# A change to a kernel

A Trainium2 kernel in raw Bass. Each change is traced through the code before it is run; then its result is given, and at the end why.

## The inputs

From the reference program:

~~~python
kernel_name = 'mk_metaformer_d2_conv_nchw2048_r4_c9b098'
~~~

The reference program's inputs, by name, type and shape:

~~~text
x: float32 [16, 512, 16, 12]
L0_conv_A: float32 [512, 512]
L0_conv_W1_t: float32 [8192, 10]
L0_conv_W2_t: float32 [10, 8192]
L0_conv_W1_c: float32 [6144, 10]
L0_conv_W2_c: float32 [10, 6144]
L0_conv_W1_s: float32 [192, 10]
L0_conv_W2_s: float32 [10, 192]
L0_conv_W_gcn: float32 [16, 16]
L0_conv_tcn_w: float32 [16, 16, 1, 3]
L0_conv_tcn_b: float32 [16]
L0_conv_res_w: float32 [16, 16, 1, 1]
L0_conv_res_b: float32 [16]
L0_conv_ln_g: float32 [16]
L0_conv_ln_b: float32 [16]
L0_ffn_Wr: float32 [8, 512]
L0_ffn_Wg: float32 [8, 352, 512]
L0_ffn_Wu: float32 [8, 352, 512]
L0_ffn_Wd: float32 [8, 512, 352]
L1_conv_A: float32 [512, 512]
L1_conv_W1_t: float32 [8192, 10]
L1_conv_W2_t: float32 [10, 8192]
L1_conv_W1_c: float32 [6144, 10]
L1_conv_W2_c: float32 [10, 6144]
L1_conv_W1_s: float32 [192, 10]
L1_conv_W2_s: float32 [10, 192]
L1_conv_W_gcn: float32 [16, 16]
L1_conv_tcn_w: float32 [16, 16, 1, 3]
L1_conv_tcn_b: float32 [16]
L1_conv_res_w: float32 [16, 16, 1, 1]
L1_conv_res_b: float32 [16]
L1_conv_ln_g: float32 [16]
L1_conv_ln_b: float32 [16]
L1_ffn_w_up: float32 [1024, 512]
L1_ffn_w_down: float32 [512, 1024]
~~~

## The kernel

This version passes the check below. Parts that the changes do not touch are left out, as marked.

~~~python
from contextlib import ExitStack
import numpy as np
import concourse.bass as bass
from concourse import mybir
F32 = mybir.dt.float32
F32R = mybir.dt.float32r
BF16 = mybir.dt.bfloat16
I32 = mybir.dt.int32
U32 = mybir.dt.uint32
ALU = mybir.AluOpType
ACT = mybir.ActivationFunctionType
AX = mybir.AxisListType.X
B, N, C, T = 16, 512, 16, 12
CT = C * T
O = 16
# ... lines 16 to 20 left out
P = 128
NK = N // P
HALF = CT // 2
TH = T // 2
TILES = B * 2
HB = B // 2
E = 8
INNER = 352
TOKENS = B * CT
# ... lines 30 to 43 left out
LEAD = 8
def ready(n):
    return n + 1 + LEAD
def free(n, depth):
    return n + 1 + LEAD - depth
def dma_ready(i):
    return (i + 2) * 16
def dma_free(i):
    return (i + 1) * 16
class Chain:
    def __init__(self, eng, sem):
        self.eng, self.sem, self.base, self.k = eng, sem, 0, 0
    def begin(self, base):
        self.base, self.k = base, 0
    def __call__(self, ins):
        self.k += 1
        ins.then_inc(self.sem, 1)
        self.eng.wait_ge(self.sem, self.base + self.k)
class Semaphores:
    def __init__(self, nc):
        self.nc, self.live, self.ctx = nc, [], ExitStack()
    def __call__(self, phase, names):
        out = []
        for n in names.split():
            base, _, count = n.partition("*")
            made = [self.ctx.enter_context(self.nc.semaphore(f"{phase}_{base}_{i}")) for i in range(int(count or 1))]
# ... lines 70 to 72 left out
    def clear(self):
        with self.nc.Block() as block:
            @block.sync
            def _(sp):
                for sem in self.live:
                    sp.sem_clear(sem)
        self.ctx.close()
        self.live = []
def load_consts(nc, s, d, y_slots):
    with ExitStack() as ctx:
        (loaded,) = s.sems("consts", "loaded")
        with nc.Block() as block:
            @block.sync
            def _(sp):
                pairs = [
                    (s.ident[:, :], d["k_ident"]), (s.tmask[:, :, :, :], d["k_tmask"]),
                    (s.foldc[:, :], d["k_foldc"]), (s.foldt[:, :, :], d["k_foldt"]),
                    (s.maskc[:, :], d["k_maskc"]), (s.maskt[:, :], d["k_maskt"]),
                    (s.wr[:, :, :], d["Wr"].rearrange("(k p) e -> p k e", p=P)),
# ... lines 92 to 94 left out
                for dst, src in pairs:
                    sp.dma_start(dst, src).then_inc(loaded, 16)
                sp.wait_ge(loaded, 16 * len(pairs))
            @block.vector
            def _(dve):
                nc.vector.memset(s.mhalf[:, :], -0.5)
                nc.vector.memset(s.c15[:, :, :], 1.5)
                nc.vector.memset(s.ones[:, :], 1.0)
def conv_loads(eng, s, d, L, loaded):
    p = lambda n: d[f"L{L}_conv_{n}"]
    wgT, tw, rwT, bias2 = staged(s)
    loads = [
# ... lines 107 to 114 left out
        (s.xnT0[HALF:HALF + 1, :, :], d["k_ones"]), (s.xnT1[HALF:HALF + 1, :, :], d["k_ones"]),
    ]
    assert len(loads) == CONV_LOADS
    for dst, src in loads:
        eng.dma_start(dst, src).then_inc(loaded, 16)
# ... lines 120 to 123 left out
def conv_weights(nc, s, L, loaded):
    with ExitStack() as ctx:
# ... lines 126 to 131 left out
        with nc.psum_tensor(f"w{L}_ps", [P, 2, 512], F32) as ps, nc.Block() as block:
            @block.vector
            def _(dve):
# ... lines 135 to 140 left out
                nc.vector.tensor_copy(lhs_i.rearrange("p (t c) -> p t c", t=T),
                                      s.ident[0:C, 0:C].unsqueeze(1).to_broadcast([C, T, C])).then_inc(replicas_done, 1)
                step(nc.vector.tensor_tensor(bias2[:, 0:O], bias2[:, 0:O], bias2[:, O:2 * O], ALU.add))
# ... lines 144 to 147 left out
                for h in range(2):
                    rows = lambda x, n: x.unsqueeze(1).to_broadcast([HALF, n, O])
# ... lines 150 to 152 left out
                    step(nc.vector.tensor_tensor(mix, rows(ps[0:HALF, h, 0:O], T), mask(0), ALU.mult))
                    for dt in (1, 2):
                        step(nc.vector.tensor_tensor(tm, rows(ps[0:HALF, h, O * dt:O * dt + O], T),
                                                     mask(dt), ALU.mult))
                        step(nc.vector.tensor_tensor(mix, mix, tm, ALU.add))
                    step(nc.vector.tensor_tensor(
                        s.res[0:HALF, h, :].rearrange("p (t o) -> p t o", o=O),
                        rows(ps[0:HALF, h, 64:64 + O], TH), own_time(s, O), ALU.mult))
            @block.tensor
            def _(pe):
                pe.wait_ge(replicas_done, 2)
                for h in range(2):
                    cols = slice(HALF * h, HALF * h + HALF)
                    nc.tensor.matmul(ps[0:HALF, h, 0:3 * O], lhs_g[:, cols], tw, start=True, stop=True)
                    last = nc.tensor.matmul(ps[0:HALF, h, 64:64 + O], lhs_i[:, cols], rwT, start=True, stop=True)
                last.then_inc(mix_done, 1)
def own_time(s, n):
    return s.tmask[:, 0, 1, 0:TH].unsqueeze(2).to_broadcast([HALF, TH, n])
def turns(eng, turn):
    turn(-2, 0, -1, second=False, third=False)
    turn(-1, 1, -1, third=False)
    with eng.Fori(0, B // 2 - 1) as i:
        turn(i * 2, 0, i)
        turn(i * 2 + 1, 1, i)
    turn(B - 2, 0, B // 2 - 1, first=False)
    turn(B - 1, 1, B // 2 - 1, first=False, second=False)
STAT_STEPS = 4
def node_stats(nc, s, step, q, eps):
    even, odd = s.bst[0:HALF, :, 1:3], s.bst[0:HALF, :, 4:6]
    nc.vector.tensor_tensor(s.mv[0:HALF, q, :, :], even, odd, ALU.add)
    step(nc.vector.tensor_tensor(s.dm[0:HALF, :], s.bst[0:HALF, :, 1], s.bst[0:HALF, :, 4], ALU.subtract))
    step(nc.vector.scalar_tensor_tensor(out=s.dm[0:HALF, :], in0=s.dm[0:HALF, :], scalar=0.25,
                                        in1=s.dm[0:HALF, :], op0=ALU.mult, op1=ALU.mult))
    step(nc.vector.scalar_tensor_tensor(out=s.dm[0:HALF, :], in0=s.mv[0:HALF, q, :, 1], scalar=1.0 / N,
                                        in1=s.dm[0:HALF, :], op0=ALU.mult, op1=ALU.add))
    return nc.vector.tensor_scalar(s.vt[0:HALF, q, :], s.dm[0:HALF, :], eps, None, ALU.add)
def minus_mean(nc, s, dve, rstd_done, shift_done, b, q):
# ... lines 190 to 323 stand in the diff
    w = s.wc if chan else s.wt
    scale = 1.0 / float(np.sqrt(np.float32(N * X)))
    xa = s.shared[:, 0:B * NK * CT].rearrange("p (b k x w) -> p b k x w", b=B, k=NK, w=W)
    mask = s.maskc if chan else s.maskt
    with ExitStack() as ctx:
        (proj_done, proj_sb, chosen, uv_done, score_done, chain_done, expd, probs, turned, turned_sb, folded) = s.sems(
            tag,
            "proj_done proj_sb chosen uv_done score_done chain_done expd probs turned turned_sb folded")
        psp = ctx.enter_context(nc.psum_tensor(f"{tag}_psp", [P, 512], F32))
        pss = [ctx.enter_context(nc.psum_tensor(f"{tag}_pss{g}", [P, 512], F32)) for g in range(2)]
        pst = [ctx.enter_context(nc.psum_tensor(f"{tag}_pst{g}", [P, 512], F32)) for g in range(2)]
        psf = [ctx.enter_context(nc.psum_tensor(f"{tag}_psf{g}", [P, 512], F32)) for g in range(2)]
        part = s.z0[:, :, :].rearrange("p k x -> p (k x)")[:, 0:n_all]
        fold = (lambda h: s.foldc[:, :]) if chan else (lambda h: s.foldt[0:n_half, h, :])
        halves = range(1) if chan else range(2)
        with nc.Block() as block:
            @block.tensor
            def _(pe):
                for x in range(X):
                    for k in range(NK):
                        last = nc.tensor.matmul(psp[PROJ * k:PROJ * k + PROJ, 0:n_all], w[:, k, x, :],
                                                xa[:, :, k, x, :],
                                                start=(x == 0), stop=(x == X - 1))
                last.then_inc(proj_done, 1)
                pe.wait_ge(proj_sb, 1)
                for g in range(2):
                    nc.tensor.matmul(psf[g][0:RANK, 0:n_all], s.choose[:, g, :], part,
                                     start=True, stop=True).then_inc(chosen, 1)
                pe.wait_ge(uv_done, 2)
                for g in range(2):
# ... lines 354 to 356 left out
                for g in range(2):
                    pe.wait_ge(probs, g + 1)
                    if chan:
                        nc.tensor.transpose(pst[g][0:n_half, 0:n_half], s.sp[0:n_half, g, 0:n_half],
                                            s.ident[0:n_half, 0:n_half]).then_inc(turned, 1)
# ... lines 362 to 370 left out
            def _(act):
                act.wait_ge(proj_done, 1)
                nc.scalar.activation(part, psp[:, 0:n_all], ACT.Copy).then_inc(proj_sb, 1)
                act.wait_ge(chosen, 1)
                nc.scalar.activation(s.su[0:RANK, 0:n_all], psf[0][0:RANK, 0:n_all], ACT.Copy).then_inc(uv_done, 1)
                for g in range(2):
                    act.wait_ge(chain_done, 2 * g + 2)
                    nc.scalar.activation(s.sp[0:n_half, g, 0:n_half], s.st[0:n_half, g, 0:n_half], ACT.Exp,
                                         bias=s.sm[0:n_half, g:g + 1],
                                         accum_out=s.sl[0:n_half, g:g + 1]).then_inc(expd, 1)
            @block.vector
            def _(dve):
# ... lines 383 to 385 left out
                for g in range(2):
                    dve.wait_ge(score_done, g + 1)
                    step(nc.vector.scalar_tensor_tensor(out=s.st[0:n_half, g, 0:n_half], in0=pss[g][0:n_half, 0:n_half],
                                                        scalar=scale, in1=mask[0:n_half, 0:n_half],
                                                        op0=ALU.mult, op1=ALU.add))
# ... lines 391 to 410 left out
def mix_channels(nc, s, tag, xn_rows):
    with ExitStack() as ctx:
# ... lines 413 to 415 left out
        xnT, big = [s.xnT0, s.xnT1, s.raw0, s.raw1], [s.k0, s.k1]
        psm = [ctx.enter_context(nc.psum_tensor(f"{tag}_ps{q}", [P, 2, 512], F32)) for q in range(2)]
        with nc.Block() as block:
            @block.sync
            def _(sp):
                for z in range(4):
                    sp.sem_inc(xn_in[z], 16)
                with sp.Fori(0, B // 4) as i:
                    for z in range(4):
                        sp.wait_ge(mixed, free(i * 4 + z, 4))
                        sp.dma_start(xnT[z][0:HALF, :, :], xn_rows[i * 4 + z]).then_inc(xn_in[z], 16)
            @block.vector
            def _(dve):
                dve.sem_inc(big_done, LEAD)
# ... lines 430 to 440 left out
            def _(pe):
                pe.sem_inc(mixed, LEAD)
# ... lines 443 to 455 left out
            def _(act):
                act.sem_inc(out_done, LEAD)
                with act.Fori(0, B // 4) as i:
                    for z in range(4):
                        b = i * 4 + z
                        act.wait_ge(mixed, ready(b))
                        nc.scalar.activation(
                            s.shared[:, bass.ds(b * (NK * CT), NK * CT)].rearrange("p (a x) -> p a x", a=2),
                            psm[z % 2][:, :, 0:2 * CT], ACT.Copy).then_inc(out_done, 1)
CENTRE_STEPS, NORM_STEPS = 3, 6
def graph_conv(nc, s, tag, xn_rows, x_in, x_out, prefetch=None):
    with ExitStack() as ctx:
        (xn_in, xr_in, sent, kron_done, kw_done, kw_sb, uv_done, uv_high, uv_sb, z_done, z_sb,
         score_done, nmax_done, expd, probs, probs_turned, probs_turned_sb, y_done, relu_done, stats_done,
         recip_done, sq_done,
         guess_done, newton_done, rstd_done, scaled, out_done, base_done, gained) = s.sems(
# ... lines 472 to 476 left out
        xnT, xr, kron, kw = [s.xnT0, s.xnT1], [s.xr0, s.xr1], [s.k0, s.k1], [s.kw0, s.kw1]
# ... lines 478 to 485 left out
        flat = lambda t: t[:, :, :].rearrange("p k t -> p (k t)")
        lanes = lambda t: flat(t).unsqueeze(2).to_broadcast([P, NK * T, O])
        gain = lambda t: t[:, :].unsqueeze(1).to_broadcast([P, T, O])
        with nc.Block() as block:
            @block.sync
            def _(sp):
                for q in range(2):
                    sp.sem_inc(xn_in[q], 16)
                    sp.sem_inc(xr_in[q], 16)
                    sp.sem_inc(sent[q], 16)
                def load(b, q):
                    sp.wait_ge(y_done, free(b, 2))
                    sp.dma_start(xnT[q][0:HALF, :, :], xn_rows[b]).then_inc(xn_in[q], 16)
# ... lines 499 to 501 left out
                def store(b, q):
                    sp.wait_ge(out_done, ready(b))
                    sp.dma_start(x_out[b], y[q][:, :, :]).then_inc(sent[q], 16)
# ... lines 505 to 521 left out
                for q in range(2):
                    sp.wait_ge(sent[q], dma_ready(B // 2 - 1))
# ... lines 524 to 535 left out
            def _(pe):
                for sem in (kw_done, uv_done, z_done, score_done, probs_turned, y_done):
                    pe.sem_inc(sem, LEAD)
# ... lines 539 to 619 left out
            def _(dve):
                for sem in (kron_done, uv_sb, nmax_done, probs, guess_done, scaled, out_done):
                    dve.sem_inc(sem, LEAD)
# ... lines 623 to 648 left out
                def split_uv(b, q):
                    dve.wait_ge(uv_high, ready(b))
                    dve.wait_ge(score_done, (b - 2) * NK + NK + LEAD)
# ... lines 652 to 664 left out
                def variance(b, q):
# ... lines 666 to 673 left out
                    nc.vector.tensor_scalar(s.rstd[:, :, :].bitcast(I32), s.guess[:, :, :], -1.0,
                                            float(0x5F3759DF), ALU.mult, ALU.add).then_inc(guess_done, 1)
                    assert step.k == NORM_STEPS
                def divide(b, q):
                    dve.wait_ge(rstd_done, ready(b))
                    nc.vector.tensor_tensor(oct_(dv[q]), oct_(dv[q]), lanes(s.rstd),
                                            ALU.mult).then_inc(scaled, 1)
                def residual(b, q, i):
                    dve.wait_ge(gained, ready(b))
                    dve.wait_ge(base_done, ready(b))
                    dve.wait_ge(sent[q], dma_free(i))
                    nc.vector.tensor_tensor(y[q][:, :, :], dv[q][:, :, :], xr[q][:, :, :], ALU.add).then_inc(out_done, 1)
# ... lines 686 to 715 left out
            def _(pool):
                pool.sem_inc(base_done, LEAD)
                pool.sem_inc(gained, LEAD)
                pool.sem_inc(rstd_done, LEAD)
                chain = Chain(pool, newton_done)
                with pool.Fori(0, B // 2) as i:
                    for q in range(2):
# ... lines 723 to 738 left out
                        last.then_inc(rstd_done, 1)
# ... lines 740 to 745 left out
            def _(act):
                for sem in (kw_sb, uv_high, z_sb, expd, probs_turned_sb, relu_done, sq_done):
                    act.sem_inc(sem, LEAD)
                def copy_kw(b, q):
                    act.wait_ge(kw_done, ready(b))
                    act.wait_ge(z_done, free(b, 2))
                    nc.scalar.activation(kw[q][0:HALF, :, :],
                                         psz[0:HALF, 0, 0:2 * (NPROJ + CT)].rearrange("p (h x) -> p h x", h=2),
                                         ACT.Copy).then_inc(kw_sb, 1)
                def high_uv(b):
# ... lines 756 to 758 left out
                    nc.scalar.activation(s.vh[0:KR, :], psz[VROW:NPROJ, 1, :], ACT.Copy).then_inc(uv_high, 1)
                def copy_z(b, q):
                    act.wait_ge(z_done, ready(b))
                    act.wait_ge(y_done, free(b, 2))
                    nc.scalar.activation(slab(z[q]), psz[:, :, 0:2 * CT], ACT.Copy).then_inc(z_sb, 1)
                def row_exp(b, k):
# ... lines 765 to 767 left out
                    nc.scalar.activation(e[k % 2][:, :], pss[k % 2][:, :], ACT.Exp,
                                         bias=s.nm2[:, k % 2:k % 2 + 1],
                                         accum_out=s.l[:, k % 2:k % 2 + 1]).then_inc(expd, 1)
                def copy_turned(b, k):
                    n = b * NK + k
                    act.wait_ge(probs_turned, ready(n))
                    nc.scalar.activation(pt[k % 2][:, :], pst[k % 2][:, :], ACT.Copy).then_inc(probs_turned_sb, 1)
# ... lines 775 to 815 left out
def route(nc, s, d):
    G = TILES * E
    with ExitStack() as ctx:
# ... lines 819 to 821 left out
        def sb(name, shape, dt=F32):
            return ctx.enter_context(nc.sbuf_tensor("r_" + name, shape, dt))
        iota, tri, logits = sb("iota", [HALF, E]), sb("tri", [HALF, 2, 2, HALF]), sb("logits", [HALF, G])
# ... lines 825 to 827 left out
        top, idx, gval, rank, keep = (sb(n, [HALF, TILES]) for n in ("top", "idx", "gval", "rank", "keep"))
# ... lines 829 to 838 left out
        psl = ctx.enter_context(nc.psum_tensor("rt_logits", [P, 512], F32))
        flat = lambda t: t[:, :, :].rearrange("p j e -> p (j e)")
# ... lines 841 to 844 left out
        with nc.Block() as block:
# ... lines 846 to 890 left out
            def _(dve):
# ... lines 892 to 904 left out
                for c in range(2):
# ... lines 906 to 918 left out
                    for e in range(E):
                        first = 0.0 if c == 0 else s.cnt[0:HALF, e:e + 1]
# ... lines 921 to 960 left out
def experts(nc, s, d, tokens, y_slots):
# ... lines 962 to 965 left out
    with ExitStack() as ctx:
# ... lines 967 to 971 left out
        def sb(name, shape, dt=F32):
            return ctx.enter_context(nc.sbuf_tensor("x_" + name, shape, dt))
        def ps(name):
            return [ctx.enter_context(nc.psum_tensor(f"ex_{name}{q}", [P, 512], F32)) for q in range(2)]
# ... lines 976 to 1056 left out
                def turn(e, q, here=True, ahead=True):
                    for n in range(NH):
                        if here:
                            hidden(e, q, n // nIK, n % nIK)
                        if ahead:
                            turn_rows(e + 1, n)
                    for t in range(EST):
                        if here:
                            down(e, t)
                        if ahead and t < EST - NH:
                            turn_rows(e + 1, NH + t)
# ... lines 1068 to 1108 left out
                def turn(e, q, here=True, ahead=True):
                    r = 1 - q
                    for n in range(NH):
                        if here:
                            hidden(e, n // nIK, n % nIK)
                            if n == 1:
                                low_down(e)
                        if ahead:
                            low_rows(e + 1, r, n)
                    for k in range(NK):
                        if ahead:
                            low_gate_up(e + 1, k)
                            if NH + k < EST:
                                low_rows(e + 1, r, NH + k)
                    if here and ahead:
                        dve.wait_ge(turned, ready((e + 1) * EST + EST - 1))
# ... lines 1125 to 1170 left out
                def turn(e, q, here=True, ahead=True):
                    r = 1 - q
                    for n in range(NH):
                        if here:
                            sigmoid(e, n // nIK, n % nIK)
                            if n == 1:
                                high_down(e)
                        if ahead:
                            high_rows(e + 1, r, n)
                    for t in range(EST):
                        if ahead and t < NK:
                            high_gate_up(e + 1, t)
                        if here:
                            send(e, t)
                        if ahead and t < EST - NH:
                            high_rows(e + 1, r, NH + t)
# ... lines 1187 to 1189 left out
def combine(nc, s, tag, raw_rows, y_slots, eps, xn_rows, x_nodes, prefetch):
    with ExitStack() as ctx:
# ... lines 1192 to 1196 left out
        raw, xnT, x2 = [s.raw0, s.raw1], [s.xnT0, s.xnT1], [s.xa0, s.xa1]
        def sb(name, shape, dt=F32):
            return [ctx.enter_context(nc.sbuf_tensor(f"cb_{name}{q}", shape, dt)) for q in range(2)]
        flat = lambda t: t[0:HALF, :, :].rearrange("p k x -> p (k x)")[:, 0:N]
# ... lines 1201 to 1203 left out
        psa = [ctx.enter_context(nc.psum_tensor(f"{tag}_a{q}", [P, 2, 512], F32)) for q in range(2)]
        psx = [ctx.enter_context(nc.psum_tensor(f"{tag}_x{q}", [P, 2, 512], F32)) for q in range(2)]
        with nc.Block() as block:
# ... lines 1207 to 1211 left out
                def turn(b, q, i, first=True, second=True, third=True):
                    if third:
                        sp.wait_ge(xn_done, ready(b))
                        sp.dma_start(xn_rows[b], xnT[q][0:HALF, :, :]).then_inc(sent[q], 16)
                    if first:
                        sp.wait_ge(xn_done, free(b + 2, 2))
                        sp.wait_ge(raw_turned, free(b + 2, 2))
                        sp.dma_start(raw[q][0:HALF, :, :], raw_rows[b + 2]).then_inc(row_in[q], 16)
# ... lines 1220 to 1229 left out
                def turn(b, q, i, first=True, second=True, third=True):
                    if first:
                        pool.reg_add(indexed, indexed, 1)
                        pool.reg_add(summed, summed, 1)
                        pool.wait_ge(started, 1)
                        pool.wait_ge(index_done, indexed)
                        pool.wait_ge(summed_done, summed)
                        for h in range(2):
                            for c in range(2):
                                nc.gpsimd.indirect_dma_start(
                                    got[q][2 * h + c], None, y_slots,
                                    bass.IndirectOffsetOnAxis(ap=idx[q][:, h, c:c + 1], axis=0)).then_inc(got_done[q], 16)
                    if second:
                        pool.wait_ge(var_done, ready(b + 1))
                        pool.wait_ge(xn_done, free(b + 1, 2))
                        nc.gpsimd.tensor_tensor(s.rs[0:HALF, 1 - q, :], s.vt[0:HALF, 1 - q, :], s.mhalf[0:HALF, :],
                                                ALU.pow).then_inc(rstd_done, 1)
# ... lines 1247 to 1266 left out
                def turn(b, q, i, first=True, second=True, third=True):
                    if first:
                        at = bass.ds((b + 2) * 2, 2)
                        nc.vector.tensor_copy(wgt[q][:, :, :], s.gates[:, at, :])
                        nc.vector.tensor_copy(idx[q][:, :, :], s.slots[:, at, :]).then_inc(index_done, 1)
                    if second:
                        weighted_sum(b + 1, 1 - q, i + q)
                        nc.vector.bn_stats(s.bst[0:HALF, 0, :], raw[1 - q][0:HALF, 0, :])
                        step(nc.vector.bn_stats(s.bst[0:HALF, 1, :], raw[1 - q][0:HALF, 1, :]))
                        node_stats(nc, s, step, 1 - q, eps).then_inc(var_done, 1)
                    if second:
                        minus_mean(nc, s, dve, rstd_done, shift_done, b + 1, 1 - q)
                    if third:
                        dve.wait_ge(back_turned, ready(b))
                        nc.vector.tensor_copy(
                            s.shared[:, bass.ds(b * (NK * CT), NK * CT)].rearrange("p (a x) -> p a x", a=2),
                            psa[q][:, :, 0:2 * CT]).then_inc(nodes_sb, 1)
                turns(dve, turn)
            @block.tensor
            def _(pe):
                pe.sem_inc(raw_turned, LEAD)
                pe.sem_inc(back_turned, LEAD)
                def node_major(src, dst, sem):
                    for k in range(NK):
                        for h in range(2):
                            c0 = CT * (k % 2) + HALF * h
# ... lines 1293 to 1295 left out
                def turn(b, q, i, first=True, second=True, third=True):
                    if third:
                        pe.wait_ge(xn_done, ready(b))
                        pe.wait_ge(nodes_sb, free(b, 2))
                        node_major(xnT[q], psa[q], back_turned)
                    if second:
                        pe.wait_ge(summed_done, ready(b + 1))
                        pe.wait_ge(x_sb, free(b + 1, 2))
                        node_major(raw[1 - q], psx[1 - q], raw_turned)
                turns(pe, turn)
            @block.scalar
            def _(act):
# ... lines 1308 to 1310 left out
                def turn(b, q, i, first=True, second=True, third=True):
                    if third:
                        act.wait_ge(raw_turned, ready(b))
                        act.wait_ge(kept[q], dma_free(i))
                        nc.scalar.activation(x2[q][:, :, :].rearrange("p (a k) x -> p a (k x)", a=2),
                                             psx[q][:, :, 0:2 * CT], ACT.Copy).then_inc(x_sb, 1)
                        act.wait_ge(x_sb, ready(b))
                        act.dma_start(x_nodes[b], x2[q][:, :, :]).then_inc(kept[q], 16)
                    if second:
                        r = 1 - q
                        act.wait_ge(shift_done, ready(b + 1))
                        act.wait_ge(back_turned, free(b + 1, 2))
                        act.wait_ge(sent[r], dma_free(i + q))
                        for h in range(2):
                            last = nc.scalar.activation(xnT[r][0:HALF, h, :], raw[r][0:HALF, h, :], ACT.Identity,
                                                        bias=s.nm[0:HALF, r, h:h + 1], scale=s.rs[0:HALF, r, h:h + 1])
                        last.then_inc(xn_done, 1)
# ... lines 1328 to 1338 left out
def quantise_weights(nc, s, loaded):
    W = NK * UP
    with ExitStack() as ctx:
# ... lines 1342 to 1346 left out
        ps = ctx.enter_context(nc.psum_tensor("qw_ps", [P, 512], F32))
# ... lines 1348 to 1369 left out
def feed_forward(nc, s, x_in, x_out):
    SQ_STEPS = 3
    with ExitStack() as ctx:
# ... lines 1373 to 1381 left out
        def sb(name, shape, dt=F32):
            return ctx.enter_context(nc.sbuf_tensor(f"ff_{name}", shape, dt))
        def pair(name, shape, dt=F32):
            return [sb(f"{name}{q}", shape, dt) for q in range(2)]
        xa, xr, ya, yo = (pair(n, [P, NK, CT]) for n in ("xa", "xr", "ya", "yo"))
# ... lines 1387 to 1397 left out
        s.bst, s.mv, s.dm = sb("bst", [P, 2, 6]), sb("mv", [P, 2, 2, 2]), sb("dm", [P, 2])
        s.vt, s.nm, s.rs = sb("vt", [P, 2, 2]), sb("nm", [P, 2, 2]), sb("rs", [P, 2, 2])
        psx = ctx.enter_context(nc.psum_tensor("ff_x", [P, 2, 512], F32))
# ... lines 1401 to 1406 left out
        with nc.Block() as block:
            @block.sync
            def _(sp):
# ... lines 1410 to 1413 left out
                def load(b, q):
                    sp.wait_ge(raw_turned, free(b, 2))
                    sp.dma_start(xa[q][:, :, :], x_in[b]).then_inc(slab_in[q], 16)
# ... lines 1417 to 1437 left out
            def _(pe):
                for sem in (raw_turned, q1_turned, up_done, q2_turned, factors, down_done):
                    pe.sem_inc(sem, LEAD)
                def turn_slab(b, q, i):
                    pe.wait_ge(slab_in[q], dma_ready(i))
                    pe.wait_ge(tn_done, free(b, 1))
                    for h in range(2):
                        for k in range(NK):
                            last = nc.tensor.transpose(psx[0:HALF, h, P * k:P * k + P],
                                                       xa[q][:, k, HALF * h:HALF * h + HALF], s.ident[:, :])
                    last.then_inc(raw_turned, 1)
# ... lines 1449 to 1489 left out
                def turn(b, q, i, first=True, second=True, third=True):
                    if first:
                        turn_slab(b + 2, q, i + 1)
                    if second:
                        go_up(b + 1, 1 - q, 0)
                    if third:
                        turn_q2(b, q, 0)
                        turn_q2(b, q, 1)
                        spread_factors(b)
                    if second:
                        go_up(b + 1, 1 - q, 1)
                    if third:
                        go_down(b)
                    if first:
                        turn_q1(b + 2, q)
                turns(pe, turn)
            @block.vector
            def _(dve):
# ... lines 1508 to 1513 left out
                def statistics(b, q):
                    stat_step.begin(b * STAT_STEPS)
                    dve.wait_ge(raw_turned, ready(b))
                    V.bn_stats(s.bst[0:HALF, 0, :], psx[0:HALF, 0, :])
                    stat_step(V.bn_stats(s.bst[0:HALF, 1, :], psx[0:HALF, 1, :]))
                    node_stats(nc, s, stat_step, q, 1e-5).then_inc(var_done, 1)
# ... lines 1520 to 1599 left out
                def turn(b, q, i, first=True, second=True, third=True):
                    if first:
                        pool.wait_ge(var_done, ready(b + 2))
                        pool.wait_ge(tn_done, free(b + 2, 2))
                        nc.gpsimd.tensor_tensor(s.rs[0:HALF, q, :], s.vt[0:HALF, q, :], s.mhalf[0:HALF, :],
                                                ALU.pow).then_inc(rstd_done, 1)
                    if third:
                        pool.wait_ge(product_done, ready(b))
                        pool.wait_ge(xr_in[q], dma_ready(i))
                        in_time = lambda t: t[:, :, :].rearrange("p k (t c) -> p k t c", c=C)
                        pool.wait_ge(sent[q], dma_free(i))
                        nc.gpsimd.tensor_tensor(yo[q][:, :, :].rearrange("p k (c t) -> p k t c", t=T),
                                                in_time(ya[q]), in_time(xr[q]), ALU.add).then_inc(out_done, 1)
                turns(pool, turn)
            @block.scalar
            def _(act):
                for sem in (tn_done, relu_done, sq_scaled, factors_sb, q1_done, q2_done[1]):
                    act.sem_inc(sem, LEAD)
                def normalised(b, q):
                    act.wait_ge(shift_done, ready(b))
                    act.wait_ge(q1f_done, free(b, 2))
                    for h in range(2):
                        last = nc.scalar.activation(tn[q][:, h, :], psx[0:HALF, h, :], ACT.Identity,
                                                    bias=s.nm[0:HALF, q, h:h + 1], scale=s.rs[0:HALF, q, h:h + 1])
                    last.then_inc(tn_done, 1)
                def round_q1(b, q):
                    act.wait_ge(q1f_done, ready(b))
                    act.wait_ge(q1_turned, free(b, 2))
                    nc.scalar.activation(q1[q][:, :, :], q1f[:, :, :], ACT.Identity,
                                         bias=s.minus_magic[0:HALF, 0:1]).then_inc(q1_done, 1)
                def relu(b, q, h):
# ... lines 1631 to 1634 left out
                    nc.scalar.activation(r[h][:, :], psu[0:HALF, :, :].rearrange("p c x -> p (c x)"), ACT.Relu,
                                         scale=dq[q][:, h:h + 1]).then_inc(relu_done, 1)
# ... lines 1637 to 1641 left out
                def scale_square(b, q, h):
# ... lines 1643 to 1645 left out
                    nc.scalar.activation(sq[q][h][:, :], sq[q][h][:, :], ACT.Identity, bias=s.magic[0:HALF, 0:1],
                                         scale=sc2[:, h:h + 1]).then_inc(sq_scaled, 1)
# ... lines 1648 to 1679 left out
def conv_buffers(nc, s, ctx, L):
    def sb(name, shape, dt=F32):
        return ctx.enter_context(nc.sbuf_tensor(f"L{L}_{name}", shape, dt))
# ... lines 1683 to 1687 left out
    s.xa0 = sb("xa0", [P, NK, CT])
    s.xa1 = sb("xa1", [P, NK, CT])
    s.xr0 = sb("xr0", [P, NK, CT])
    s.xr1 = sb("xr1", [P, NK, CT])
# ... lines 1692 to 1697 left out
    s.sqr = sb("sqr", [P, NK, CT])
    s.na = sb("na", [P, NK, CT])
    s.xnT0 = sb("xnT0", [P, 2, N])
    s.xnT1 = sb("xnT1", [P, 2, N])
    s.raw0 = sb("raw0", [P, 2, N])
    s.raw1 = sb("raw1", [P, 2, N])
# ... lines 1704 to 1713 left out
    s.e0 = sb("e0", [P, N])
    s.e1 = sb("e1", [P, N])
    s.p0 = sb("p0", [P, N])
    s.p1 = sb("p1", [P, N])
    s.pt0 = sb("pt0", [P, N])
    s.pt1 = sb("pt1", [P, N])
# ... lines 1720 to 1722 left out
    s.sp = sb("sp", [P, 2, P])
# ... lines 1724 to 1730 left out
    s.bst = sb("bst", [P, 2, 6])
    s.mv = sb("mv", [P, 2, 2, 2])
    s.vt = sb("vt", [P, 2, 2])
    s.nm = sb("nm", [P, 2, 2])
    s.rs = sb("rs", [P, 2, 2])
# ... lines 1736 to 1747 left out
    s.shared = sb("shared", [P, B * NK * CT])
# ... lines 1749 to 1773 left out
def build(nc, d, out):
    node_major = lambda a: a.rearrange("b (k p) x -> b p k x", p=P)
    rows = lambda a: a.rearrange("(b h p) n -> b p h n", b=B, h=2)
    dram = lambda n, shape, dt=F32: nc.dram_tensor(n, shape, dt, kind="Internal").ap()
    xn_rows, raw_rows = dram("xn_rows", [TOKENS, N]), dram("raw_rows", [TOKENS, N])
# ... lines 1779 to 1782 left out
    def sb(ctx, name, shape, dt=F32):
        return ctx.enter_context(nc.sbuf_tensor("s_" + name, shape, dt))
    with ExitStack() as top:
        s.ident = sb(top, "ident", [P, P])
# ... lines 1787 to 1792 left out
        s.mhalf = sb(top, "mhalf", [P, 2])
        s.c15 = sb(top, "c15", [P, NK, T])
        s.ones = sb(top, "ones", [P, P])
        s.wr = sb(top, "wr", [P, NK, E])
        s.logits = sb(top, "logits", [E, TOKENS])
# ... lines 1798 to 1883 left out
~~~

## The check

Each version is built for the chip and then run in the instruction-level simulator with its race detector on. The run must end, and the outputs must be finite and agree with the reference within bounds. A version can fail by a data race, a semaphore race, a deadlock, NaN or inf, wrong values, a read of memory that it has not written, or a refusal by the build. The simulator fills memory that was never written with NaN and refuses most reads of bytes that still belong to an earlier tile. The race detector takes semaphore waits and drains, with what follows from them, as order. Queue order serves between TensorE's matmuls and transposes, except in the row-tile case below; on another engine it does not order a compute instruction's write after an earlier compute instruction's read, whatever the distance. It also counts as data races, when nothing orders them, two engines on one PSUM bank and 32-partition quadrant, reads included; two matmuls from different row tiles of one tiling mode into one bank and quadrant; and two Pool instructions in which different Q7 cores both read or both write the same 16 partitions, the cores being counted from each operand's start partition. A wait on an engine's compute instruction covers its earlier compute instructions. Most reads of SBUF or PSUM bytes last written under another tensor's name are refused, padding included.

## Change 1, to the kernel above

~~~diff
--- before.py
+++ after.py
@@ -190,134 +190,163 @@
     dve.wait_ge(rstd_done, ready(b))
     nc.vector.scalar_tensor_tensor(out=s.nm[0:HALF, q, :], in0=s.mv[0:HALF, q, :, 0], scalar=-0.5,
                                    in1=s.rs[0:HALF, q, :], op0=ALU.mult, op1=ALU.mult).then_inc(shift_done, 1)
+def since(eng, sem, n):
+    if n > 0:
+        eng.wait_ge(sem, n)
+def stats_of(nc, s, step, rows, q, eps):
+    nc.vector.bn_stats(s.bst[0:HALF, 0, :], rows[0])
+    step(nc.vector.bn_stats(s.bst[0:HALF, 1, :], rows[1]))
+    nc.vector.bn_aggr(s.mv[0:HALF, q, 0, :], s.bst[0:HALF, 0, :])
+    step(nc.vector.bn_aggr(s.mv[0:HALF, q, 1, :], s.bst[0:HALF, 1, :]))
+    return nc.vector.tensor_scalar(s.vt[0:HALF, q, :], s.mv[0:HALF, q, :, 1], eps, None, ALU.add)
+def root(nc, s, q):
+    return nc.gpsimd.tensor_tensor(s.rs[0:HALF, q, :], s.vt[0:HALF, q, :], s.mhalf[0:HALF, :], ALU.pow)
+def shift(nc, s, q):
+    return nc.vector.scalar_tensor_tensor(out=s.nm[0:HALF, q, :], in0=s.mv[0:HALF, q, :, 0], scalar=-1.0,
+                                          in1=s.rs[0:HALF, q, :], op0=ALU.mult, op1=ALU.mult)
+def halves_of(*tensors):
+    return [t[0:HALF, h, :] for t in tensors for h in range(2)]
+def pairs(flat):
+    return [(flat[i], flat[i + 1]) for i in range(0, len(flat), 2)]
 def normalise(nc, s, tag, src, eps, xn_rows, keep=None, prefetch=None):
     route = keep is not None
+    D = 2 if route else 3
     with ExitStack() as ctx:
         (xa_in, sent, kept, slab_turned, stats_done, var_done, rstd_done, shift_done, xn_done, xn_turned,
          nodes_sb, logits_done, logits_sb, raw_done) = s.sems(
             tag,
-            "xa_in*2 sent*2 kept*2 slab_turned stats_done var_done rstd_done shift_done xn_done "
+            "xa_in*4 sent*4 kept*3 slab_turned stats_done var_done rstd_done shift_done xn_done "
             "xn_turned nodes_sb logits_done logits_sb raw_done")
-        xa, xnT, raw = [s.xa0, s.xa1], [s.xnT0, s.xnT1], [s.raw0, s.raw1]
-        psx = [ctx.enter_context(nc.psum_tensor(f"{tag}_psx{q}", [P, 2, 512], F32)) for q in range(2)]
+        xa = [s.xa0, s.xa1, s.xr0, s.xr1]
+        xn = pairs(halves_of(s.xnT0, s.xnT1) + [t[0:HALF, :] for t in (s.e0, s.e1, s.p0, s.p1)])
+        raw = pairs(halves_of(s.raw0, s.raw1) + [t[0:HALF, :] for t in (s.pt0, s.pt1)])
+        na = [s.na, s.sqr]
+        psx = [ctx.enter_context(nc.psum_tensor(f"{tag}_psx{q}", [P, 2, 512], F32)) for q in range(D)]
         psa = ctx.enter_context(nc.psum_tensor(f"{tag}_psa", [P, 2, 512], F32))
-        psl = ctx.enter_context(nc.psum_tensor(f"{tag}_psl", [P, 512], F32))
+        psl = ctx.enter_context(nc.psum_tensor(f"{tag}_psl", [P, 512], F32)) if route else None
         with nc.Block() as block:
             @block.sync
             def _(sp):
-                for q in range(2):
-                    sp.sem_inc(sent[q], 16)
-                    sp.sem_inc(xa_in[q], 16)
-                def turn(b, q, i, first=True, second=True, third=True):
-                    if first:
-                        sp.wait_ge(slab_turned, free(b + 2, 2))
-                        sp.dma_start(xa[q][:, :, :], src[b + 2]).then_inc(xa_in[q], 16)
-                    if third:
-                        sp.wait_ge(xn_done, ready(b))
-                        sp.dma_start(xn_rows[b], xnT[q][0:HALF, :, :]).then_inc(sent[q], 16)
-                turns(sp, turn)
-                for q in range(2):
-                    sp.wait_ge(sent[q], dma_ready(B // 2 - 1))
+                def load(b):
+                    since(sp, slab_turned, b - 3)
+                    sp.dma_start(xa[b % 4][:, :, :], src[b]).then_inc(xa_in[b % 4], 16)
+                for b in range(4):
+                    load(b)
+                for b in range(B):
+                    if route:
+                        sp.wait_ge(raw_done, b + 1)
+                        for h in range(2):
+                            sp.dma_start(keep[b][:, h, :], raw[b % 3][h]).then_inc(kept[b % 3], 16)
+                    sp.wait_ge(xn_done, b + 1)
+                    for h in range(2):
+                        sp.dma_start(xn_rows[b][:, h, :], xn[b % 4][h]).then_inc(sent[b % 4], 16)
+                    if b + 4 < B:
+                        load(b + 4)
+                for z in range(4):
+                    sp.wait_ge(sent[z], B // 4 * 32)
+                for z in range(3) if route else ():
+                    sp.wait_ge(kept[z], len(range(z, B, 3)) * 32)
             @block.tensor
             def _(pe):
-                for sem in (slab_turned, xn_turned, logits_done):
-                    pe.sem_inc(sem, LEAD)
-                def turn(b, q, i, first=True, second=True, third=True):
-                    if first:
-                        pe.wait_ge(xa_in[q], dma_ready(i + 1))
-                        pe.wait_ge(xn_done, free(b + 2, 2))
-                        if route:
-                            pe.wait_ge(raw_done, free(b + 2, 2))
+                def turn_slab(b):
+                    pe.wait_ge(xa_in[b % 4], (b // 4 + 1) * 16)
+                    since(pe, xn_done, b - D + 1)
+                    if route:
+                        since(pe, raw_done, b - D + 1)
+                    for h in range(2):
+                        for k in range(NK):
+                            last = nc.tensor.transpose(psx[b % D][0:HALF, h, P * k:P * k + P],
+                                                       xa[b % 4][:, k, HALF * h:HALF * h + HALF], s.ident[:, :])
+                    last.then_inc(slab_turned, 1)
+                def logits(b):
+                    pe.wait_ge(nodes_sb, b + 1)
+                    since(pe, logits_sb, b)
+                    for k in range(NK):
+                        last = nc.tensor.matmul(psl[0:E, 0:CT], s.wr[:, k, :], na[b % 2][:, k, :],
+                                                start=(k == 0), stop=(k == NK - 1))
+                    last.then_inc(logits_done, 1)
+                def turn_back(b):
+                    pe.wait_ge(xn_done, b + 1)
+                    since(pe, nodes_sb, b)
+                    for k in range(NK):
                         for h in range(2):
-                            for k in range(NK):
-                                last = nc.tensor.transpose(psx[q][0:HALF, h, P * k:P * k + P],
-                                                           xa[q][:, k, HALF * h:HALF * h + HALF], s.ident[:, :])
-                        last.then_inc(slab_turned, 1)
-                    if third and route:
-                        pe.wait_ge(nodes_sb, ready(b))
-                        pe.wait_ge(logits_sb, free(b, 1))
-                        for k in range(NK):
-                            last = nc.tensor.matmul(psl[0:E, 0:CT], s.wr[:, k, :], s.na[:, k, :],
-                                                    start=(k == 0), stop=(k == NK - 1))
-                        last.then_inc(logits_done, 1)
-                    if second:
-                        pe.wait_ge(xn_done, ready(b + 1))
-                        pe.wait_ge(nodes_sb, ready(b))
-                        for k in range(NK):
-                            for h in range(2):
-                                c0 = CT * (k % 2) + HALF * h
-                                last = nc.tensor.transpose(psa[:, k // 2, c0:c0 + HALF],
-                                                           xnT[1 - q][0:HALF, h, P * k:P * k + P],
-                                                           s.ident[0:HALF, 0:HALF])
-                        last.then_inc(xn_turned, 1)
-                turns(pe, turn)
+                            c0 = CT * (k % 2) + HALF * h
+                            last = nc.tensor.transpose(psa[:, k // 2, c0:c0 + HALF], xn[b % 4][h][:, P * k:P * k + P],
+                                                       s.ident[0:HALF, 0:HALF])
+                    last.then_inc(xn_turned, 1)
+                for b in range(D):
+                    turn_slab(b)
+                for b in range(B):
+                    if route and b > 0:
+                        logits(b - 1)
+                    turn_back(b)
+                    if b + D < B:
+                        turn_slab(b + D)
+                if route:
+                    logits(B - 1)
             @block.vector
             def _(dve):
-                for sem in (var_done, shift_done, nodes_sb, logits_sb):
-                    dve.sem_inc(sem, LEAD)
                 step = Chain(dve, stats_done)
-                def turn(b, q, i, first=True, second=True, third=True):
-                    if second:
-                        step.begin((b + 1) * STAT_STEPS)
-                        dve.wait_ge(slab_turned, ready(b + 1))
-                        nc.vector.bn_stats(s.bst[0:HALF, 0, :], psx[1 - q][0:HALF, 0, :])
-                        step(nc.vector.bn_stats(s.bst[0:HALF, 1, :], psx[1 - q][0:HALF, 1, :]))
-                        node_stats(nc, s, step, 1 - q, eps).then_inc(var_done, 1)
-                    if second and not route:
-                        minus_mean(nc, s, dve, rstd_done, shift_done, b + 1, 1 - q)
-                    if third:
-                        dve.wait_ge(xn_turned, ready(b))
-                        if route:
-                            dve.wait_ge(logits_done, free(b, 1))
-                            dst = s.na[:, :, :].rearrange("p (a k) x -> p a (k x)", a=2)
-                        else:
-                            dst = s.shared[:, bass.ds(b * (NK * CT), NK * CT)].rearrange("p (a x) -> p a x", a=2)
-                        nc.vector.tensor_copy(dst, psa[:, :, 0:2 * CT]).then_inc(nodes_sb, 1)
-                    if second and route:
-                        minus_mean(nc, s, dve, rstd_done, shift_done, b + 1, 1 - q)
-                    if third and route:
-                        dve.wait_ge(logits_done, ready(b))
-                        nc.vector.tensor_copy(s.logits[:, bass.ds(b * CT, CT)], psl[0:E, 0:CT]).then_inc(logits_sb, 1)
-                turns(dve, turn)
+                def copy_nodes(b):
+                    dve.wait_ge(xn_turned, b + 1)
+                    since(dve, logits_done, b - 1)
+                    nc.vector.tensor_copy(na[b % 2][:, :, :].rearrange("p (a k) x -> p a (k x)", a=2),
+                                          psa[:, :, 0:2 * CT]).then_inc(nodes_sb, 1)
+                def copy_logits(b):
+                    dve.wait_ge(logits_done, b + 1)
+                    nc.vector.tensor_copy(s.logits[:, b * CT:b * CT + CT], psl[0:E, 0:CT]).then_inc(logits_sb, 1)
+                def take_shift(b):
+                    dve.wait_ge(rstd_done, b + 1)
+                    shift(nc, s, b % 2).then_inc(shift_done, 1)
+                def statistics(b):
+                    dve.wait_ge(slab_turned, b + 1)
+                    stats_of(nc, s, step, [psx[b % D][0:HALF, h, :] for h in range(2)], b % 2,
+                             eps).then_inc(var_done, 1)
+                for b in range(B + 3):
+                    if route and 0 <= b - 2 < B:
+                        copy_nodes(b - 2)
+                    if 0 <= b - 1 < B:
+                        take_shift(b - 1)
+                    if b < B:
+                        statistics(b)
+                    if route and 0 <= b - 3 < B:
+                        copy_logits(b - 3)
             @block.gpsimd
             def _(pool):
-                pool.sem_inc(rstd_done, LEAD)
-                with pool.Fori(0, B // 2) as i:
-                    for q in range(2):
-                        b = i * 2 + q
-                        pool.wait_ge(var_done, ready(b))
-                        pool.wait_ge(xn_done, free(b, 2))
-                        nc.gpsimd.tensor_tensor(s.rs[0:HALF, q, :], s.vt[0:HALF, q, :], s.mhalf[0:HALF, :],
-                                                ALU.pow).then_inc(rstd_done, 1)
+                for b in range(B):
+                    pool.wait_ge(var_done, b + 1)
+                    since(pool, xn_done, b - 1)
+                    root(nc, s, b % 2).then_inc(rstd_done, 1)
             @block.scalar
             def _(act):
-                act.sem_inc(xn_done, LEAD)
-                act.sem_inc(raw_done, LEAD)
-                for q in range(2):
-                    act.sem_inc(kept[q], 16)
                 if prefetch:
                     prefetch(act)
-                with act.Fori(0, B // 2) as i:
-                    for q in range(2):
-                        b = i * 2 + q
-                        if route:
-                            act.wait_ge(var_done, ready(b))
-                            act.wait_ge(kept[q], dma_free(i))
-                            nc.scalar.activation(raw[q][0:HALF, :, :], psx[q][0:HALF, :, :],
-                                                 ACT.Copy).then_inc(raw_done, 1)
-                        act.wait_ge(shift_done, ready(b))
-                        act.wait_ge(xn_turned, free(b, 2))
-                        act.wait_ge(sent[q], dma_free(i))
-                        for h in range(2):
-                            last = nc.scalar.activation(xnT[q][0:HALF, h, :], psx[q][0:HALF, h, :], ACT.Identity,
-                                                        bias=s.nm[0:HALF, q, h:h + 1], scale=s.rs[0:HALF, q, h:h + 1])
-                        last.then_inc(xn_done, 1)
-                        if route:
-                            act.wait_ge(raw_done, ready(b))
-                            act.dma_start(keep[b], raw[q][0:HALF, :, :]).then_inc(kept[q], 16)
-                if route:
-                    for q in range(2):
-                        act.wait_ge(kept[q], dma_ready(B // 2 - 1))
+                def keep_raw(b):
+                    act.wait_ge(var_done, b + 1)
+                    since(act, kept[b % 3], b // 3 * 32)
+                    for h in range(2):
+                        last = nc.scalar.activation(raw[b % 3][h], psx[b % D][0:HALF, h, :], ACT.Copy)
+                    last.then_inc(raw_done, 1)
+                def apply_norm(b):
+                    act.wait_ge(shift_done, b + 1)
+                    since(act, xn_turned, b - 3)
+                    since(act, sent[b % 4], b // 4 * 32)
+                    for h in range(2):
+                        last = nc.scalar.activation(xn[b % 4][h], psx[b % D][0:HALF, h, :], ACT.Identity,
+                                                    bias=s.nm[0:HALF, b % 2, h:h + 1], scale=s.rs[0:HALF, b % 2, h:h + 1])
+                    last.then_inc(xn_done, 1)
+                def copy_nodes(b):
+                    act.wait_ge(xn_turned, b + 1)
+                    nc.scalar.activation(
+                        s.shared[:, b * (NK * CT):(b + 1) * (NK * CT)].rearrange("p (a x) -> p a x", a=2),
+                        psa[:, :, 0:2 * CT], ACT.Copy).then_inc(nodes_sb, 1)
+                for b in range(B + 1):
+                    if route and b < B:
+                        keep_raw(b)
+                    if b < B:
+                        apply_norm(b)
+                    if not route and b > 0:
+                        copy_nodes(b - 1)
 def small_attention(nc, s, tag, chan):
     W, X = (C, T) if chan else (T, C)
     n_all, n_half = B * W, HB * W
~~~

### Trace

**Step 1. The diff, hunk by hunk.**
- New helpers: `since` (a wait only when n > 0), `stats_of` (`bn_stats`, `bn_aggr`, `tensor_scalar` on `s.bst`, `s.mv`, `s.vt`), `root` (Pool pow into `s.rs`), `shift` (`s.nm`), `halves_of`, `pairs`.
- `normalise` header: D = 2 with route, 3 without. `xa_in*4`, `sent*4`, `kept*3`. `xa` adds `xr0`, `xr1`. `xn` adds `e0,e1,p0,p1`. `raw` adds `pt0,pt1`. `na` adds `sqr`. `psx` has D tensors; `psl` exists only with route.
- Sync: unrolled. It now issues the `keep` stores too, in halves.
- Tensor: `turn_slab`, `logits`, `turn_back`, unrolled.
- Vector: new order; the `s.shared` copy leaves this engine.
- Pool: unrolled.
- Scalar: `keep_raw`, `apply_norm`, and `copy_nodes` without route. The LEAD increments are gone everywhere.

**Step 2. Space and shapes.** PSUM without route: 3·2 + 2 = 8 banks. With route: 4 + 2 + 1 = 7. Both fit in eight. SBUF gains nothing. The `xn` flat list has 4 + 4 = 8 entries, giving four pairs; `raw` has 4 + 2 = 6, giving three. Each entry is [96, 512] F32, since `xnT0[0:96, h, :]` and `e0[0:96, :]` agree. `xn_rows[b][:, h, :]` is [96, 512] under `"(b h p) n -> b p h n"`. `sqr` and `na` are both [P, NK, CT]. The name `pairs` is also a local in `load_consts`, which shadows nothing needed there.

**Step 3. Do the statistics keep their meaning?** The old code used fields 1:3 and 4:6 of `bst` as mean and sum of squares for the even and odd halves, summed the means and used scalar -0.5. `bn_aggr` on the six fields gives mean and variance in `mv[q, h, 0:2]`. `shift` then uses -1.0 on a full mean, and `vt` takes `mv[..., 1]` plus eps. The old variance was M2/N + 0.25·(difference)², the same population variance. The factors are consistent.

**Step 4. Vector hazards inside `stats_of`.** `step(bn_stats ...)` waits, covering both `bst` writes. `step(bn_aggr ...)` waits, covering both `mv` writes and both `bst` reads. So the next slab's `bn_stats` may overwrite `bst`. The Chain never calls `begin`, so base stays 0 and k rises 1..32; the semaphore has the same count.

**Step 5. Two-deep `mv`, `vt`, `rs`, `nm`.** Slab 2 reuses slot 0.
- `mv[0]` was read by `shift(0)` in iteration 1. Is that read done? Iteration 1's `statistics(1)` issues chain steps after it and waits on them, covering the earlier instruction.
- `vt[0]` was read by Pool `root(0)`; `take_shift(0)` waited for `rstd_done` ≥ 1.
- `rs[0]`: `root(2)` waits `xn_done` ≥ 1, so `apply_norm(0)` is finished, and behind it `shift(0)`.
- `nm[0]`: `shift(2)` waits `rstd_done` ≥ 3, whose producer had waited `xn_done` ≥ 1.

All four have a covering wait. The Pool operands all start at partition 0, so each Q7 core keeps its own partitions.

**Step 6. The `xa` ring.** `load(4)` waits `slab_turned` ≥ 1, so slab 0 has been transposed. `load(15)` waits 12, so slab 11 is done. PE waits `xa_in[0]` ≥ 32 for slab 4. Could a later load fill that count? `load(8)` waits `slab_turned` ≥ 5, after PE passed the wait. One DMA per semaphore is in flight, which is the rule the Trainium skill gives in "DMA: Bandwidth & Descriptors".

**Step 7. The `xn` ring and `sent`.** Each slab posts two DMAs, 32. `apply_norm(4)` waits `sent[0]` ≥ 32 and `xn_turned` ≥ 1; `apply_norm(15)` waits `sent[3]` ≥ 96 and `xn_turned` ≥ 12. Two DMAs share one semaphore, but the waited value is always the full total issued so far, because the next pair needs `xn_done` from the waiting instruction. The end waits 4·32 = 128, the full total.

**Step 8. The `raw` ring and `kept`.** `keep_raw(3)` waits `kept[0]` ≥ 32; `keep_raw(15)` waits 160 after slabs 0, 3, 6, 9, 12. Final waits are 192, 160, 160 for 6, 5, 5 slabs. The stores are issued after `raw_done` ≥ b + 1, and `raw_done` hangs on the second activation, covering both halves.

**Step 9. PSUM banks.** `turn_slab(b)` waits `xn_done` ≥ b − D + 1. For route b = 2: `xn_done` ≥ 1 and `raw_done` ≥ 1. `statistics(0)` is behind `shift_done`, hence also finished. DVE and ACT on the same `psx` banks: `keep_raw(b)` waits `var_done` ≥ b + 1, and `apply_norm` waits `shift_done`, so DVE's reads have ended. `psa`: PE waits `nodes_sb` ≥ b before rewriting, the copier waits `xn_turned` ≥ b + 1. `psl`: `logits(b)` waits `logits_sb` ≥ b. `na[b % 2]` is rewritten only after `logits_done` ≥ b − 1, meaning slab b − 2's matmuls. No bank is shared unordered.

**Step 10. Deadlock, route.** PE: slabs 0, 1; back(0); slab 2; logits(0), back(1), slab 3; logits(1), back(2). DVE iteration 2: `copy_nodes(0)` needs back(0), which needs `shift(0)` from iteration 1; then `shift(1)`, `statistics(2)` needs slab 2. Iteration 3: `copy_nodes(1)` needs back(1), after logits(0), which needs `nodes_sb` 1, present. `copy_logits(0)` comes last. Iteration 4: `copy_nodes(2)` needs PE past logits(1), needing `logits_sb` 1 from iteration 3 and `nodes_sb` 2. The end: `copy_nodes(15)` in iteration 17, then logits(15), then `copy_logits(15)` in iteration 18. SP: at b it waits `raw_done`, `xn_done`, then `slab_turned` ≥ b + 1, already true. No cycle.

**Step 11. Deadlock, no route.** PE: slabs 0, 1, 2, back(0), slab 3 on `xn_done` ≥ 1, back(1) on `nodes_sb` ≥ 1. ACT: norm(0), norm(1), copy(0), norm(2), copy(1). Norm(2) needs slab 2, turned up front. Middle b = 8: PE back(8) needs `nodes_sb` 8, copy(7), which ACT issues after norm(8). Norm(8) needs slab 8, turned after back(5). The last copy(15) runs at b = 16. It drains.

**Step 12. Legality of moved work.** ACT reads `psa` and writes `s.shared` as [128, 2, 384]: ScalarE may read PSUM. `s.shared` gets all 16 slabs. Pool touches only SBUF. The new stores start in SBUF.

**Step 13. The prefetch beside newly used buffers.** `prefetch(act)` may run `conv_loads` during `normalise`, writing row `HALF` of `xnT0` and `xnT1`; the ring uses rows 0:96, so those do not meet. Some other targets come from `staged(s)`. Do they lie in `e0..p1`, `xr0` or `xr1`? The definition and lines 107 to 114 are left out, so this cannot be closed. An overlap would give a race or wrong weights.

**Step 14. First reads under their own names.** `e*`, `p*`, `pt*`, `xr*` and `sqr` are written in this phase before each read, under the same names, and all come from `conv_buffers` alongside `xa0`. Earlier phases are separated by Blocks.

**Step 15. Weighing.** No printed line yields a fault. The riskiest new access is the four-deep `xn` ring through `e0..p1`, rewritten by ACT under PE and DMA reads; `since(act, xn_turned, b - 3)` with `since(act, sent[b % 4], b // 4 * 32)` closes it. The remaining doubt is the unseen staging area of the prefetch, where a race would come first. The forecast is a pass.

Verdict before the run: it passes the check (chance of passing: 79 in 100).

### Result

The version passed the check. It also gave the right result on a Trainium2 chip.

## Why change 1 passed

A near version failed with a data race:

~~~text
PsumBankConflict: PSUM bank conflict (core 0): Activation READ(n1_psx0) and the earlier DVE READ(n1_psx0) both use PSUM bank 0, partitions 0-31, and nothing orders them: the earlier instruction is DVE instruction #595 and engine Activation is only synchronized with DVE instructions through #594.
Prior Instruction I-3742 : DVE BNStats wait:S[n1_slab_turned_0]>=1 out=[dt.float32@L0_bst_set:[[12, 96], [1, 6]]] in=[dt.float32@n1_psx0_set:[[1024, 96], [1, 512]]] 
Current Instruction I-4030 : ACT Activation wait:S[n1_slab_turned_0]>=1 out=[dt.float32@L0_raw0_set:[[1024, 96], [1, 512]]] in=[dt.float32@n1_psx0_set:[[1024, 96], [1, 512]], 0, 1, 0] func=ActivationFunctionType.Copy 
~~~

From that version to this one:

~~~diff
--- before.py
+++ after.py
@@ -323,5 +323,5 @@
                     prefetch(act)
                 def keep_raw(b):
-                    act.wait_ge(slab_turned, b + 1)
+                    act.wait_ge(var_done, b + 1)
                     since(act, kept[b % 3], b // 3 * 32)
                     for h in range(2):
@@ -341,11 +341,9 @@
                         s.shared[:, b * (NK * CT):(b + 1) * (NK * CT)].rearrange("p (a x) -> p a x", a=2),
                         psa[:, :, 0:2 * CT], ACT.Copy).then_inc(nodes_sb, 1)
-                if route:
-                    keep_raw(0)
                 for b in range(B + 1):
+                    if route and b < B:
+                        keep_raw(b)
                     if b < B:
                         apply_norm(b)
-                    if route and b + 1 < B:
-                        keep_raw(b + 1)
                     if not route and b > 0:
                         copy_nodes(b - 1)
~~~

The easiest place to break is `psx`, which VectorE reads with `bn_stats` while ScalarE reads the same banks for the raw copy and the normalisation. Both engines become ready once TensorE has turned the slab.

In this version `keep_raw` starts with `act.wait_ge(var_done, b + 1)`. `var_done` is raised by the last instruction of `stats_of`, issued after both `bn_stats` of that slab, and the `step` waits have already covered those. So ScalarE's first read of `psx[b % D]` follows VectorE's last one. `apply_norm` is behind `shift_done`, which comes from a later VectorE instruction.

The near version waited `act.wait_ge(slab_turned, b + 1)` in `keep_raw`. Its message shows the outcome: the `BNStats` and the `Activation` both carry `n1_slab_turned_0>=1`, both read `n1_psx0` in bank 0, partitions 0-31, and ScalarE knows VectorE only through #594 while the read is #595.

The deciding rule, that two engines may not touch one PSUM bank and quadrant at once even to read, comes from the message. The Trainium skill's PSUM page agrees, reporting the collision for a ScalarE read with a VectorE read on trn2. The near version on a chip: not run. Moving `keep_raw` in the loop would not by itself order the pair; the changed wait does.

The trace in hindsight. The forecast was right. Step 9 decided it: "`keep_raw(b)` waits `var_done` ≥ b + 1", so VectorE's reads of `psx` have ended, which is exactly the line the near version lacked. The counts hold: 8 and 7 banks, 32 chain steps, `sent` 128, `kept` 192, 160, 160. Step 15 named the `xn` ring as the riskiest new access; the near run shows the `psx` banks as a place that did break. Step 13 rested on left-out lines, namely the targets of the prefetch; the pass settles that doubt for the checker.

To carry over. When a pipeline is reordered so that ScalarE and VectorE both read a PSUM tile filled by TensorE, check that the second reader waits on a semaphore raised after the first reader's last access, not only on the TensorE one.
